# A change to a kernel

A Trainium2 kernel in raw Bass. Each change is traced through the code before it is run; then its result is given, and at the end why.

## The inputs

The reference program's inputs, by name, type and shape:

~~~text
x: float32 [16, 512, 384]
adj: float32 [16, 512, 512]
L0_gnn_Wq: float32 [384, 384]
L0_gnn_bq: float32 [384]
L0_gnn_Wk: float32 [384, 384]
L0_gnn_bk: float32 [384]
L0_gnn_Wv: float32 [384, 384]
L0_gnn_bv: float32 [384]
L0_gnn_beta: float32 []
L1_gnn_Wq: float32 [384, 384]
L1_gnn_Wk: float32 [384, 384]
L1_gnn_Wv: float32 [384, 384]
L1_gnn_bv: float32 [384]
L1_gnn_Wo: float32 [384, 384]
L1_gnn_bo: float32 [384]
~~~

## The kernel

This version passes the check below.

~~~python
from contextlib import ExitStack
import concourse.bass as bass
from concourse import mybir
F32 = mybir.dt.float32
F32R = mybir.dt.float32r
ACT = mybir.ActivationFunctionType
ALU = mybir.AluOpType
AX = mybir.AxisListType
B, N, D, H = 16, 512, 384, 12
HD = D // H
P = 128
NT = N // P
DT = D // P
HC = P // HD
STEPS = DT
TILES = HC * NT
UNITS = 2 * NT
KS = 3 * HD
RING = 4
TRING = 3
SCORE_UNITS = [range(0, 3), range(3, 6), range(6, 9), range(9, 12), range(12, 15), range(15, 16), (), ()]
HEAD_UNITS = [next(u for u, r in enumerate(SCORE_UNITS) if NT * j + NT - 1 in r) for j in range(HC)]
def per_graph(layer):
    kinds = {"scores": H * NT, "qk": 2 * DT, "hT": DT, "v": NT, "post": NT}
    return {**kinds, "zero": DT, "spread": DT} if layer else kinds
def chunk_ahead(c, n):
    return (c + n) // DT, (c + n) % DT
def extras(c, u, layer):
    d1, a1 = chunk_ahead(c, 1)
    d2, a2 = chunk_ahead(c, 2)
    out = [("scores", d1, a1 * TILES + n) for n in SCORE_UNITS[u]]
    out += [("shift", d1, a1 * HC + j) for j in range(HC) if HEAD_UNITS[j] == u]
    if u < 2:
        out += [("qk", d2, 2 * a2 + u)]
    if u == 3 and layer:
        out += [("zero", d2, a2), ("spread", 0, c)]
    if c == 0:
        out += {3: [("stats", 1, 0)], 4: [("post", -1, 0), ("post", -1, 1)], 5: [("relu", 1, 0), ("post", -1, 2), ("post", -1, 3)],
                7: [("hT", 1, i) for i in range(DT)]}.get(u, [])
    if c == 0 and u >= 4:
        out += [("bias", 1, u - 4)]
    if c > 0 and u in (5, 7):
        out += [("v", 1, 2 * (c - 1) + (u - 5) // 2)]
    return out
def opening(layer):
    zero = [[("zero", 1, a)] if layer else [] for a in range(2)]
    out = [("stats", 1, 0), ("relu", 1, 0)] + [("hT", 1, i) for i in range(DT)]
    out += [("qk", 1, 0), ("qk", 1, 1)] + zero[0] + [("bias", 1, i) for i in range(NT)] + [("v", 1, i) for i in range(NT)]
    out += [("qk", 1, 2), ("qk", 1, 3)] + zero[1]
    for j in range(HC):
        out += [("scores", 1, j * NT + t) for t in range(NT)] + [("shift", 1, j)]
    return out
def closing():
    return [("post", -1, i) for i in range(NT)]
def runs(part, d):
    return not (part == "first" and d < 0 or part == "last" and d > 0)
class Ring:
    def __init__(self, layer):
        kinds = per_graph(layer)
        body = [i for c in range(STEPS) for u in range(UNITS) for i in extras(c, u, layer) if i[0] in kinds]
        self.slot, self.before = {}, {}
        last = [None] * RING
        for part, graph in (("opening", -1), ("first", 0), ("middle", 1), ("middle again", 2), ("last", 3), ("closing", 4)):
            items = {"opening": opening(layer), "closing": closing()}.get(part, body)
            for at, (kind, d, i) in enumerate(x for x in items if x[0] in kinds):
                if not runs(part, d):
                    continue
                s = at % RING
                p = last[s]
                self.slot[part, kind, d, i] = s
                self.before[part, kind, d, i] = None if p is None else (p[0], p[1] - graph, p[2])
                last[s] = (kind, graph + d, i)
        for (part, *item), s in self.slot.items():
            if part == "middle again":
                assert self.slot["middle", *item] == s
                assert self.before["middle", *item] == self.before[part, *item]
def layer_program(nc, layer, x_in, adj, wq, wk, wv, wo, bq, bk, bv, bo, beta, x_out, mem):
    scale = float(HD) ** -0.5 if layer == 0 else float(D) ** -0.5
    masked = -(2.0 ** 56)
    ring = Ring(layer)
    kinds = per_graph(layer)
    m = mem
    with ExitStack() as ctx:
        def sem(name):
            return ctx.enter_context(nc.semaphore(f"{name}_{layer}"))
        weights_in, x_loaded, adj_loaded = sem("weights_in"), sem("x_loaded"), sem("adj_loaded")
        res_loaded, stacked, x_stored = sem("res_loaded"), sem("stacked"), sem("x_stored")
        const_set, ident_cleared, beta_done = sem("const_set"), sem("ident_cleared"), sem("beta_done")
        ready = {k: sem(f"{k}_ready") for k in kinds}
        probT_ready, pv_done = sem("probT_ready"), sem("pv_done")
        done = {k: sem(f"{k}_done") for k in kinds}
        shift_step, shift_done, exp_done = sem("shift_step"), sem("shift_done"), sem("exp_done")
        den_done, recip_done = sem("den_done"), sem("recip_done")
        probT_act, probT_dve, hi_done, ksum_done, o_done = (
            sem("probT_act"), sem("probT_dve"), sem("hi_done"), sem("ksum_done"), sem("o_done"))
        stats_done, mv_done, rstd_step, h_done = sem("stats_done"), sem("mv_done"), sem("rstd_step"), sem("h_done")
        mask_done, bias_done, biassum_done = sem("mask_done"), sem("bias_done"), sem("biassum_done")
        res_done = sem("res_done")
        block = ctx.enter_context(nc.Block())
        STACK_DMAS = 6 * HC
        WEIGHTS = 6 if layer else 7
        def nth(kind, b, i):
            return kinds[kind] * b + i + 1
        def bodies(eng, body):
            body("first", 0, 0)
            with eng.Fori(0, (B - 2) // 2) as pair:
                body("middle", pair * 2 + 1, 1)
                body("middle", pair * 2 + 2, 0)
            body("last", B - 1, (B - 1) % 2)
        def slab(par, a, d=0):
            return (par + d + a) % 2
        @block.sync
        def _(sp):
            for dst, src in ((m.wq, wq), (m.wk, wk), (m.wv, wv)) + (((m.wo, wo),) if layer else ()):
                sp.dma_start(dst[:], src.rearrange("(t p) n -> p t n", p=P)).then_inc(weights_in, 16)
            for dst, src in [(m.bvb, bv)] + ([(m.bob, bo)] if layer else []):
                sp.dma_start(dst[:], src.rearrange("(a n) -> a n", a=1).to_broadcast([P, D])).then_inc(weights_in, 16)
            if layer == 0:
                sp.dma_start(m.bq[:], bq).then_inc(weights_in, 16)
                sp.dma_start(m.bk[:], bk).then_inc(weights_in, 16)
                sp.dma_start(m.beta[:], beta.rearrange("(a n) -> a n", a=1).to_broadcast([P, 1])).then_inc(weights_in, 16)
            def load_graph(b, par):
                sp.dma_start(m.xin[:], x_in[b].rearrange("(t p) n -> p t n", p=P)).then_inc(x_loaded, 16)
                sp.dma_start(m.bias[par][:], adj[b].rearrange("(t p) n -> p t n", p=P)).then_inc(adj_loaded, 16)
            def load_residual(b):
                sp.dma_start(m.res[:], x_in[b].rearrange("(t p) n -> p t n", p=P)).then_inc(res_loaded, 16)
            def stack(b, a, to, half):
                sp.wait_ge(done["qk"], nth("qk", b, 2 * a + half))
                dst = (m.qst, m.kst)[half][to]
                for j in range(HC):
                    for g, src in enumerate(((m.qhi, m.qhi, m.qlo), (m.khi, m.klo, m.khi))[half]):
                        sp.dma_start(dst[HD * g:HD * (g + 1), j, :].bitcast(F32),
                                     src[HD * j:HD * (j + 1), :].bitcast(F32)).then_inc(stacked, 16)
            def store(b):
                if layer:
                    sp.wait_ge(done["post"], nth("post", b, NT - 1))
                else:
                    sp.wait_ge(res_done, NT * (b + 1) + 2)
                sp.dma_start(x_out[b].rearrange("(t p) n -> p t n", p=P), m.res[:]).then_inc(x_stored, 16)
            def body(part, b, par):
                for c in range(STEPS):
                    if c == 0 and runs(part, 1):
                        load_graph(b + 1, 1 - par)
                    for u in range(UNITS):
                        for kind, d, i in extras(c, u, layer):
                            if kind == "qk" and runs(part, d):
                                stack(b + d, i // 2, slab(par, i // 2, d), i % 2)
                    if c == 0 and part != "first":
                        store(b - 1)
                    if c == 0:
                        if part != "first":
                            sp.wait_ge(x_stored, 16 * b)
                        load_residual(b)
            load_graph(0, 0)
            for kind, d, i in opening(layer):
                if kind == "qk":
                    stack(0, i // 2, i // 2 % 2, i % 2)
            bodies(sp, body)
            store(B - 1)
            sp.wait_ge(x_stored, 16 * B)
        @block.tensor
        def _(pe):
            def item(part, kind, d, i, b, par):
                g = b + d
                to = m.ring[:, ring.slot[part, kind, d, i], :]
                before = ring.before[part, kind, d, i]
                if before is not None:
                    k0, d0, i0 = before
                    pe.wait_ge(done[k0], nth(k0, b + d0, i0))
                if kind == "hT":
                    pe.wait_ge(h_done, NT * (g + 1))
                    for t in range(NT):
                        last = nc.tensor.transpose(to[:, P * t:P * (t + 1)], m.xin[:, t, P * i:P * (i + 1)], m.ident[:])
                if kind == "qk":
                    pe.wait_ge(done["hT"], nth("hT", g, DT - 1))
                    w, a = (m.wq, m.wk)[i % 2], i // 2
                    for t in range(DT):
                        last = nc.tensor.matmul(to, w[:, t, P * a:P * (a + 1)], m.hT[:, t, :], start=t == 0, stop=t == DT - 1)
                if kind == "v":
                    for t in range(DT):
                        last = nc.tensor.matmul(to[:, 0:D], m.hT[:, t, P * i:P * (i + 1)], m.wv[:, t, :], start=t == 0, stop=t == DT - 1)
                if kind == "scores":
                    a, j, t = i // TILES, i // NT % HC, i % NT
                    if i % TILES == 0:
                        pe.wait_ge(stacked, 16 * STACK_DMAS * (DT * g + a + 1))
                    at = slab(par, a, d)
                    last = nc.tensor.matmul(to, m.qst[at][0:KS, j, P * t:P * (t + 1)], m.kst[at][0:KS, j, :], start=True, stop=True)
                if kind == "zero":
                    pe.wait_ge(ksum_done, DT * g + i + 1)
                    for t in range(NT):
                        last = nc.tensor.matmul(to[:, HC * t:HC * (t + 1)], m.qhi[:, P * t:P * (t + 1)], m.ksum[:], start=True, stop=True)
                if kind == "spread":
                    pe.wait_ge(recip_done, DT * g + i + 1)
                    for t in range(NT):
                        for j in range(HC):
                            last = nc.tensor.matmul(to[HD * j:HD * (j + 1), P * t:P * (t + 1)],
                                                    m.recip[par][:, t, HC * i + j:HC * i + j + 1].to_broadcast([P, HD]),
                                                    m.ident[:], start=True, stop=True)
                if kind == "post":
                    if i == 0:
                        pe.wait_ge(o_done, DT * (g + 1))
                    for t in range(DT):
                        o = m.oT[:, t, P * i:P * (i + 1)]
                        if layer:
                            last = nc.tensor.matmul(to[:, 0:D], o, m.wo[:, t, :], start=t == 0, stop=t == DT - 1)
                        else:
                            last = nc.tensor.transpose(to[:, P * t:P * (t + 1)], o, m.ident[:])
                last.then_inc(ready[kind], 1)
            def pv(s, first, par, c, kt):
                pe.wait_ge(probT_act, UNITS * s + 2 * kt + 2)
                pe.wait_ge(probT_dve, UNITS * s + 2 * kt + 2)
                if kt == 0 and not first:
                    pe.wait_ge(o_done, s)
                for j in range(HC):
                    last = nc.tensor.matmul(m.psO[HD * j:HD * (j + 1), :], m.v[par][:, kt, P * c + HD * j:P * c + HD * (j + 1)],
                                            m.probT[:, kt % 2, j, :], start=kt == 0, stop=kt == NT - 1)
                last.then_inc(pv_done, 1)
            def body(part, b, par):
                for c in range(STEPS):
                    s = DT * b + c
                    opens = part == "first" and c == 0
                    if c == 0:
                        pe.wait_ge(done["v"], nth("v", b, NT - 1))
                    for u in range(UNITS):
                        kt, pair = u // 2, u % 2
                        for kind, d, i in extras(c, u, layer):
                            if kind == "scores" and runs(part, d):
                                item(part, kind, d, i, b, par)
                        for n in range(2):
                            j, use = 2 * pair + n, 2 * u + n
                            if kt == 0:
                                pe.wait_ge(exp_done, TILES * s + NT * (j + 1))
                            if not (opens and use < TRING):
                                pe.wait_ge((probT_dve, probT_act)[n], UNITS * s + u - 1 + n)
                            for t in range(NT):
                                last = nc.tensor.transpose(m.psT[:, (2 * UNITS * c + use) % TRING, P * t:P * (t + 1)],
                                                           m.prob[slab(par, c)][:, j, t, P * kt:P * (kt + 1)], m.ident[:])
                            last.then_inc(probT_ready, 1)
                        if u == 0 and not opens:
                            pv(s - 1, part == "first" and c == 1, par if c else 1 - par, (c - 1) % DT, NT - 1)
                        for kind, d, i in extras(c, u, layer):
                            if kind in kinds and kind != "scores" and runs(part, d):
                                item(part, kind, d, i, b, par)
                        if u in (2, 4, 6):
                            pv(s, opens, par, c, u // 2 - 1)
            pe.wait_ge(const_set, m.consts)
            pe.wait_ge(weights_in, 16 * WEIGHTS)
            for kind, d, i in opening(layer):
                if kind in kinds:
                    item("opening", kind, d, i, -1, 1)
            bodies(pe, body)
            pv(DT * B - 1, False, (B - 1) % 2, DT - 1, NT - 1)
            for kind, d, i in closing():
                item("closing", kind, d, i, B, B % 2)
        @block.vector
        def _(dve):
            def carry(u):
                nc.vector.memset(m.tick[:, u:u + 1], 0.0)
            def item(part, kind, d, i, b, par):
                g = b + d
                if kind in kinds:
                    frm = m.ring[:, ring.slot[part, kind, d, i], :]
                if kind == "scores":
                    a, j, t = i // TILES, i // NT % HC, i % NT
                    nc.vector.tensor_tensor_reduce(out=m.prob[slab(par, a, d)][:, j, t, :], in0=frm, in1=m.bias[(par + d) % 2][:, t, :],
                                                   scale=1.0, scalar=-3.0e38, op0=ALU.add, op1=ALU.max,
                                                   accum_out=m.max[:, t, j:j + 1]).then_inc(done["scores"], 1)
                if kind == "shift":
                    a, j = i // HC, i % HC
                    q = DT * g + a
                    dve.wait_ge(done["scores"], nth("scores", g, NT * i + NT - 1))
                    top, shift = m.max[:, :, j], m.shift[:, :, j]
                    if not (part == "opening"):
                        dve.wait_ge(exp_done, TILES * (q - 1) + NT * (j + 1))
                    if layer == 0:
                        nc.vector.tensor_scalar(shift, top, -scale, None, ALU.mult).then_inc(shift_done, 1)
                    else:
                        n = 2 * (HC * q + j)
                        nc.vector.tensor_scalar(m.topzero[:], top, 0.0, 1.0e30, ALU.is_equal, ALU.mult).then_inc(shift_step, 1)
                        dve.wait_ge(shift_step, n + 1)
                        nc.vector.scalar_tensor_tensor(out=m.mark[:], in0=m.rowsum[slab(par, a, d)][:, :, j], scalar=0.0, in1=m.topzero[:],
                                                       op0=ALU.is_equal, op1=ALU.mult).then_inc(shift_step, 1)
                        dve.wait_ge(shift_step, n + 2)
                        nc.vector.scalar_tensor_tensor(out=shift, in0=top, scalar=-scale, in1=m.mark[:],
                                                       op0=ALU.mult, op1=ALU.subtract).then_inc(shift_done, 1)
                if kind == "zero":
                    dve.wait_ge(ready["zero"], nth("zero", g, i))
                    if i == 0:
                        dve.wait_ge(biassum_done, g + 1)
                    nc.vector.tensor_tensor(m.rowsum[slab(par, i, d)][:], frm[:, 0:TILES].rearrange("p (t j) -> p t j", t=NT),
                                            m.biassum[(par + d) % 2][:].to_broadcast([P, NT, HC]), ALU.add).then_inc(done["zero"], 1)
                if kind == "qk":
                    a = i // 2
                    dve.wait_ge(hi_done, nth("qk", g, i))
                    hi, lo = ((m.qhi, m.qlo), (m.khi, m.klo))[i % 2]
                    b1 = (m.bq, m.bk)[i % 2][:, a:a + 1] if layer == 0 else 0.0
                    if layer and i % 2:
                        nc.vector.tensor_scalar(m.ksum[:], m.headmask[:], m.ksum1[:], None, ALU.mult).then_inc(ksum_done, 1)
                    nc.vector.scalar_tensor_tensor(out=lo[:], in0=frm, scalar=b1, in1=hi[:].bitcast(F32),
                                                   op0=ALU.add, op1=ALU.subtract).then_inc(done["qk"], 1)
                if kind == "v":
                    dve.wait_ge(ready["v"], nth("v", g, i))
                    nc.vector.tensor_tensor(m.v[(par + d) % 2][:, i, :], frm[:, 0:D], m.bvb[:], ALU.add).then_inc(done["v"], 1)
                if kind == "stats":
                    dve.wait_ge(x_loaded, 16 * (g + 1))
                    for t in range(NT):
                        nc.vector.bn_stats(m.stats[:, t, :], m.xin[:, t, :]).then_inc(stats_done, 1)
                    if part != "opening":
                        dve.wait_ge(h_done, NT * g)
                    dve.wait_ge(stats_done, NT * (g + 1))
                    carry(UNITS)
                    for t in range(NT):
                        nc.vector.bn_aggr(m.mv[:, t, :], m.stats[:, t, :]).then_inc(mv_done, 1)
                if kind == "bias":
                    bias = m.bias[(par + d) % 2][:, i, :]
                    n = NT * g + i
                    if i == 0:
                        dve.wait_ge(adj_loaded, 16 * (g + 1))
                    if layer == 0:
                        if not (part == "opening" and i == 0):
                            dve.wait_ge(bias_done, n)
                        nc.vector.tensor_scalar(m.mask[:], bias, 0.0, masked, ALU.is_le, ALU.mult).then_inc(mask_done, 1)
                        dve.wait_ge(mask_done, n + 1)
                        nc.vector.scalar_tensor_tensor(out=bias, in0=bias, scalar=m.betas[:], in1=m.mask[:],
                                                       op0=ALU.mult, op1=ALU.add).then_inc(bias_done, 1)
                    else:
                        nc.vector.tensor_scalar(bias, bias, 2.0 / scale, None, ALU.mult).then_inc(bias_done, 1)
                        if i == NT - 1:
                            dve.wait_ge(bias_done, n + 1)
                            nc.vector.tensor_reduce(m.biassum[(par + d) % 2][:], m.bias[(par + d) % 2][:], AX.X,
                                                    ALU.add).then_inc(biassum_done, 1)
                if kind == "post":
                    dve.wait_ge(ready["post"], nth("post", g, i))
                    if layer:
                        if i == 0:
                            dve.wait_ge(res_done, g + 1)
                        nc.vector.tensor_tensor(m.res[:, i, :], frm[:, 0:D], m.res[:, i, :], ALU.add).then_inc(done["post"], 1)
                    else:
                        dve.wait_ge(res_done, NT * g + i + 1)
                        nc.vector.tensor_tensor(m.onorm[:, i % 2, :].rearrange("p (h e) -> p h e", h=H),
                                                frm[:, 0:D].rearrange("p (h e) -> p h e", h=H),
                                                m.recip[(par + d) % 2][:, i, :].rearrange("p (h o) -> p h o", o=1).to_broadcast([P, H, HD]),
                                                ALU.mult).then_inc(done["post"], 1)
            def o_out(s, c):
                dve.wait_ge(pv_done, NT * (s + 1))
                dve.wait_ge(done["spread"], s + 1)
                nc.vector.tensor_tensor(m.oT[:, c, :], m.psO[:], m.rspread[:], ALU.mult).then_inc(o_done, 1)
            def body(part, b, par):
                for c in range(STEPS):
                    s = DT * b + c
                    opens = part == "first" and c == 0
                    for u in range(UNITS):
                        kt, pair = u // 2, u % 2
                        todo = [x for x in extras(c, u, layer) if runs(part, x[1])]
                        tiles = [x for x in todo if x[0] == "scores"]
                        if tiles:
                            _, d, i = tiles[-1]
                            if tiles[0][2] == 0:
                                dve.wait_ge(bias_done, NT * (b + d + 1))
                            dve.wait_ge(ready["scores"], nth("scores", b + d, i))
                            carry(u)
                        for kind, d, i in tiles:
                            item(part, kind, d, i, b, par)
                        if u == 0:
                            dve.wait_ge(exp_done, TILES * (s + 1))
                            if not opens:
                                dve.wait_ge(recip_done, s)
                            nc.vector.tensor_scalar(m.den[:], m.sums[slab(par, c)][:], 1.0e-30, None, ALU.add).then_inc(den_done, 1)
                            dve.wait_ge(den_done, s + 1)
                            nc.vector.reciprocal(m.recip[par][:, :, HC * c:HC * (c + 1)], m.den[:]).then_inc(recip_done, 1)
                        if u == 0 and layer and not opens:
                            o_out(s - 1, (c - 1) % DT)
                        dve.wait_ge(probT_ready, 2 * UNITS * s + 2 * u + 2)
                        if not (opens and kt < 2):
                            dve.wait_ge(pv_done, NT * s + kt - 1)
                        nc.vector.tensor_copy(m.probT[:, kt % 2, 2 * pair + 1, :],
                                              m.psT[:, (2 * UNITS * c + 2 * u + 1) % TRING, :]).then_inc(probT_dve, 1)
                        for kind, d, i in todo:
                            if kind != "scores":
                                item(part, kind, d, i, b, par)
            dve.wait_ge(weights_in, 16 * WEIGHTS)
            dve.wait_ge(const_set, m.consts)
            if layer == 0:
                nc.vector.tensor_scalar(m.betas[:], m.beta[:], 1.0 / scale, None, ALU.mult).then_inc(beta_done, 1)
                dve.wait_ge(beta_done, 1)
            for kind, d, i in opening(layer):
                if kind == "zero" and i == 0:
                    continue
                if kind == "scores":
                    if i == 0:
                        dve.wait_ge(bias_done, NT)
                    dve.wait_ge(ready["scores"], nth("scores", 0, i))
                item("opening", kind, d, i, -1, 1)
                if kind == "bias" and i == NT - 1 and layer:
                    item("opening", "zero", 1, 0, -1, 1)
            bodies(dve, body)
            if layer:
                o_out(DT * B - 1, DT - 1)
            for kind, d, i in closing():
                item("closing", kind, d, i, B, B % 2)
        @block.scalar
        def _(act):
            def item(part, kind, d, i, b, par):
                g = b + d
                if kind in kinds:
                    frm = m.ring[:, ring.slot[part, kind, d, i], :]
                if kind == "shift":
                    a, j = i // HC, i % HC
                    q = DT * g + a
                    at = slab(par, a, d)
                    act.wait_ge(shift_done, HC * q + j + 1)
                    if j == 0 and not (part == "opening" or part == "first" and a <= 1 and d == 0):
                        act.wait_ge(den_done, q - 1)
                    for t in range(NT):
                        tile = m.prob[at][:, j, t, :]
                        nc.scalar.activation(tile, tile, ACT.Exp, bias=m.shift[:, t, j:j + 1], scale=scale,
                                             accum_out=m.sums[at][:, t, j:j + 1]).then_inc(exp_done, 1)
                if kind == "relu":
                    act.wait_ge(rstd_step, 4 * (g + 1))
                    for t in range(NT):
                        nc.scalar.activation(m.xin[:, t, :], m.xin[:, t, :], ACT.Relu, bias=m.nmr[:, t:t + 1],
                                             scale=m.rstd[:, t:t + 1]).then_inc(h_done, 1)
                if kind == "hT":
                    act.wait_ge(ready["hT"], nth("hT", g, i))
                    nc.scalar.activation(m.hT[:, i, :], frm, ACT.Copy).then_inc(done["hT"], 1)
                if kind == "qk":
                    act.wait_ge(ready["qk"], nth("qk", g, i))
                    a = i // 2
                    if not (part == "opening" and a == 0):
                        act.wait_ge(stacked, 16 * STACK_DMAS * (DT * g + a))
                    if layer == 0:
                        nc.scalar.activation((m.qhi, m.khi)[i % 2][:], frm, ACT.Identity,
                                             bias=(m.bq, m.bk)[i % 2][:, a:a + 1]).then_inc(hi_done, 1)
                    elif i % 2 == 0:
                        nc.scalar.activation(m.qhi[:], frm, ACT.Copy).then_inc(hi_done, 1)
                    else:
                        nc.scalar.activation(m.khi[:], frm, ACT.Copy, accum_out=m.ksum1[:]).then_inc(hi_done, 1)
                if kind == "spread":
                    act.wait_ge(ready["spread"], nth("spread", g, i))
                    if not (part == "first" and i == 0):
                        act.wait_ge(o_done, DT * g + i)
                    nc.scalar.activation(m.rspread[:], frm, ACT.Copy).then_inc(done["spread"], 1)
            def o_out(s, c):
                act.wait_ge(pv_done, NT * (s + 1))
                nc.scalar.activation(m.oT[:, c, :], m.psO[:], ACT.Copy).then_inc(o_done, 1)
            def body(part, b, par):
                for c in range(STEPS):
                    s = DT * b + c
                    opens = part == "first" and c == 0
                    for u in range(UNITS):
                        kt, pair = u // 2, u % 2
                        act.wait_ge(probT_ready, 2 * UNITS * s + 2 * u + 1)
                        if not (opens and kt < 2):
                            act.wait_ge(pv_done, NT * s + kt - 1)
                        nc.scalar.activation(m.probT[:, kt % 2, 2 * pair, :],
                                             m.psT[:, (2 * UNITS * c + 2 * u) % TRING, :], ACT.Copy).then_inc(probT_act, 1)
                        if u == 0 and layer == 0 and not opens:
                            o_out(s - 1, (c - 1) % DT)
                        for kind, d, i in extras(c, u, layer):
                            if runs(part, d):
                                item(part, kind, d, i, b, par)
            act.wait_ge(weights_in, 16 * WEIGHTS)
            for kind, d, i in opening(layer):
                item("opening", kind, d, i, -1, 1)
            bodies(act, body)
            if layer == 0:
                o_out(DT * B - 1, DT - 1)
        @block.gpsimd
        def _(pool):
            def item(part, kind, d, i, b, par):
                g = b + d
                if kind == "relu":
                    n = 4 * g
                    pool.wait_ge(mv_done, NT * (g + 1))
                    if part != "opening":
                        pool.wait_ge(h_done, NT * g)
                    nc.gpsimd.tensor_tensor(m.veps[:], m.mv[:, :, 1], m.eps[:], ALU.add).then_inc(rstd_step, 1)
                    pool.wait_ge(rstd_step, n + 1)
                    nc.gpsimd.tensor_tensor(m.rstd[:], m.veps[:], m.neghalf[:], ALU.pow).then_inc(rstd_step, 1)
                    pool.wait_ge(rstd_step, n + 2)
                    nc.gpsimd.tensor_tensor(m.meanr[:], m.mv[:, :, 0], m.rstd[:], ALU.mult).then_inc(rstd_step, 1)
                    pool.wait_ge(rstd_step, n + 3)
                    nc.gpsimd.tensor_tensor(m.nmr[:], m.meanr[:], m.negone[:], ALU.mult).then_inc(rstd_step, 1)
                if kind == "post" and layer == 0:
                    if i == 0:
                        pool.wait_ge(res_loaded, 16 * (g + 1))
                    pool.wait_ge(done["post"], nth("post", g, i))
                    nc.gpsimd.tensor_tensor(m.res[:, i, :], m.res[:, i, :], m.onorm[:, i % 2, :], ALU.add).then_inc(res_done, 1)
            def body(part, b, par):
                for c in range(STEPS):
                    for u in range(UNITS):
                        for kind, d, i in extras(c, u, layer):
                            if runs(part, d):
                                item(part, kind, d, i, b, par)
                    if c == DT - 1 and layer:
                        pool.wait_ge(res_loaded, 16 * (b + 1))
                        nc.gpsimd.tensor_tensor(m.res[:], m.res[:], m.bob[:].rearrange("p (a n) -> p a n", a=1).to_broadcast([P, NT, D]),
                                                ALU.add).then_inc(res_done, 1)
            if layer == 0:
                nc.gpsimd.memset(m.onorm[:], 0.0).then_inc(res_done, 2)
            nc.gpsimd.memset(m.neghalf[:], -0.5).then_inc(const_set, 1)
            nc.gpsimd.memset(m.negone[:], -1.0).then_inc(const_set, 1)
            nc.gpsimd.memset(m.eps[:], 1e-5).then_inc(const_set, 1)
            nc.gpsimd.memset(m.ident[:], 0.0).then_inc(ident_cleared, 1)
            nc.gpsimd.memset(m.headmask[:], 1.0).then_inc(ident_cleared, 1)
            pool.wait_ge(ident_cleared, 2)
            nc.gpsimd.affine_select(out=m.ident[:], in_=m.ident[:], compare_op=ALU.not_equal, fill=1.0, base=0,
                                    pattern=[[-1, P]], channel_multiplier=1).then_inc(const_set, 1)
            nc.gpsimd.affine_select(out=m.headmask[:], in_=m.headmask[:], compare_op=ALU.is_ge, fill=0.0, base=0,
                                    pattern=[[-HD, HC]], channel_multiplier=1).then_inc(ident_cleared, 1)
            pool.wait_ge(ident_cleared, 3)
            nc.gpsimd.affine_select(out=m.headmask[:], in_=m.headmask[:], compare_op=ALU.is_ge, fill=0.0, base=HD - 1,
                                    pattern=[[HD, HC]], channel_multiplier=-1).then_inc(const_set, 1)
            pool.wait_ge(const_set, m.consts)
            if layer:
                pool.wait_ge(weights_in, 16 * WEIGHTS)
            for kind, d, i in opening(layer):
                item("opening", kind, d, i, -1, 1)
            bodies(pool, body)
            for kind, d, i in closing():
                item("closing", kind, d, i, B, B % 2)
class Memory:
    def __init__(self, nc, ctx):
        def sb(name, shape, dt=F32):
            return ctx.enter_context(nc.sbuf_tensor(name, shape, dt))
        def ps(name, shape):
            return ctx.enter_context(nc.psum_tensor(name, shape, F32))
        self.consts = 5
        self.wq, self.wk, self.wv, self.wo = (sb(n, [P, DT, D]) for n in ("wq", "wk", "wv", "wo"))
        self.bq, self.bk = sb("bq", [P, DT]), sb("bk", [P, DT])
        self.bvb, self.bob = sb("bvb", [P, D]), sb("bob", [P, D])
        self.beta, self.betas = sb("beta", [P, 1]), sb("betas", [P, 1])
        self.ident, self.headmask = sb("ident", [P, P]), sb("headmask", [P, HC])
        self.neghalf, self.negone, self.eps = (sb(n, [P, NT]) for n in ("neghalf", "negone", "eps"))
        self.xin, self.res = sb("xin", [P, NT, D]), sb("res", [P, NT, D])
        self.stats, self.mv = sb("stats", [P, NT, 6]), sb("mv", [P, NT, 2])
        self.veps, self.rstd, self.meanr, self.nmr = (sb(n, [P, NT]) for n in ("veps", "rstd", "meanr", "nmr"))
        self.hT = sb("hT", [P, DT, N])
        self.qhi, self.qlo, self.khi, self.klo = (sb(n, [P, N], F32R) for n in ("qhi", "qlo", "khi", "klo"))
        self.qst = [sb(f"qst{a}", [P, HC, N], F32R) for a in range(2)]
        self.kst = [sb(f"kst{a}", [P, HC, N], F32R) for a in range(2)]
        self.v = [sb(f"v{i}", [P, NT, D]) for i in range(2)]
        self.bias = [sb(f"bias{i}", [P, NT, N]) for i in range(2)]
        self.biassum = [sb(f"biassum{i}", [P, NT, 1]) for i in range(2)]
        self.mask = sb("mask", [P, N])
        self.prob = [sb(f"prob{i}", [P, HC, NT, N]) for i in range(2)]
        self.probT = sb("probT", [P, 2, HC, N])
        self.max, self.shift = sb("max", [P, NT, HC]), sb("shift", [P, NT, HC])
        self.topzero, self.mark = sb("topzero", [P, NT]), sb("mark", [P, NT])
        self.rowsum = [sb(f"rowsum{i}", [P, NT, HC]) for i in range(2)]
        self.sums = [sb(f"sums{i}", [P, NT, HC]) for i in range(2)]
        self.den = sb("den", [P, NT, HC])
        self.recip = [sb(f"recip{i}", [P, NT, H]) for i in range(2)]
        self.rspread = sb("rspread", [P, N])
        self.ksum1, self.ksum = sb("ksum1", [P, 1]), sb("ksum", [P, HC], F32R)
        self.tick = sb("tick", [P, UNITS + 1])
        self.oT, self.onorm = sb("oT", [P, DT, N]), sb("onorm", [P, 2, D])
        self.psT = ps("psT", [P, TRING, N])
        self.psO = ps("psO", [P, N])
        self.ring = ps("ring", [P, RING, N])
def two_attention_layers(nc: bass.Bass, x, adj, wq0, bq0, wk0, bk0, wv0, bv0, beta0, wq1, wk1, wv1, bv1, wo1, bo1, out):
    x1 = nc.dram_tensor("x_between", [B, N, D], F32, kind="Internal").ap()
    with ExitStack() as ctx:
        mem = Memory(nc, ctx)
        layer_program(nc, 0, x, adj, wq0, wk0, wv0, None, bq0, bk0, bv0, None, beta0, x1, mem)
        layer_program(nc, 1, x1, adj, wq1, wk1, wv1, wo1, None, None, bv1, bo1, None, out, mem)
def kernel(x, adj, L0_gnn_Wq, L0_gnn_bq, L0_gnn_Wk, L0_gnn_bk, L0_gnn_Wv, L0_gnn_bv, L0_gnn_beta,
           L1_gnn_Wq, L1_gnn_Wk, L1_gnn_Wv, L1_gnn_bv, L1_gnn_Wo, L1_gnn_bo):
    import numpy as _np
    import concourse.bacc as _bacc
    from concourse import mybir as _mybir
    from concourse.bass_utils import run_bass_kernel_spmd as _run
    def columns(a):
        return _np.asarray(a).reshape(-1, 128).T
    ins = {
        "x": x, "adj": adj,
        "wq0": L0_gnn_Wq, "bq0": columns(L0_gnn_bq), "wk0": L0_gnn_Wk, "bk0": columns(L0_gnn_bk),
        "wv0": L0_gnn_Wv, "bv0": L0_gnn_bv, "beta0": _np.asarray(L0_gnn_beta).reshape(1),
        "wq1": _np.asarray(L1_gnn_Wq).T, "wk1": _np.asarray(L1_gnn_Wk).T, "wv1": _np.asarray(L1_gnn_Wv).T,
        "bv1": L1_gnn_bv, "wo1": _np.asarray(L1_gnn_Wo).T, "bo1": L1_gnn_bo,
    }
    nc = _bacc.Bacc("TRN2", target_bir_lowering=False, num_devices=1)
    arrays, args = {}, []
    for name, a in ins.items():
        a = _np.ascontiguousarray(a)
        arrays[f"in_{name}"] = a
        args.append(nc.dram_tensor(f"in_{name}", a.shape, _mybir.dt.from_np(a.dtype), kind="ExternalInput").ap())
    out = nc.dram_tensor("out_x", (16, 512, 384), _mybir.dt.float32, kind="ExternalOutput").ap()
    two_attention_layers(nc, *args, out)
    r = _run(nc, [arrays], core_ids=[0])
    return r.results[0]["out_x"]
~~~

## The check

Each version is built for the chip and then run in the instruction-level simulator with its race detector on. The run must end, and the outputs must be finite and agree with the reference within bounds. A version can fail by a data race, a semaphore race, a deadlock, NaN or inf, wrong values, a read of memory that it has not written, or a refusal by the build. The simulator fills memory that was never written with NaN and refuses most reads of bytes that still belong to an earlier tile. The race detector takes semaphore waits and drains, with what follows from them, as order. Queue order serves between TensorE's matmuls and transposes, except in the row-tile case below; on another engine it does not order a compute instruction's write after an earlier compute instruction's read, whatever the distance. It also counts as data races, when nothing orders them, two engines on one PSUM bank and 32-partition quadrant, reads included; two matmuls from different row tiles of one tiling mode into one bank and quadrant; and two Pool instructions in which different Q7 cores both read or both write the same 16 partitions, the cores being counted from each operand's start partition. A wait on an engine's compute instruction covers its earlier compute instructions. Most reads of SBUF or PSUM bytes last written under another tensor's name are refused, padding included.

## Change 1, to the kernel above

~~~diff
--- before.py
+++ after.py
@@ -19,6 +19,7 @@
 RING = 4
 TRING = 3
 SCORE_UNITS = [range(0, 3), range(3, 6), range(6, 9), range(9, 12), range(12, 15), range(15, 16), (), ()]
+EXP_UNITS = [(), (), range(0, 3), range(3, 6), range(6, 9), range(9, 12), range(12, 14), range(14, 16)]
 HEAD_UNITS = [next(u for u, r in enumerate(SCORE_UNITS) if NT * j + NT - 1 in r) for j in range(HC)]
 def per_graph(layer):
     kinds = {"scores": H * NT, "qk": 2 * DT, "hT": DT, "v": NT, "post": NT}
@@ -32,16 +33,22 @@
     out += [("shift", d1, a1 * HC + j) for j in range(HC) if HEAD_UNITS[j] == u]
     if u < 2:
         out += [("qk", d2, 2 * a2 + u)]
-    if u == 3 and layer:
-        out += [("zero", d2, a2), ("spread", 0, c)]
+    if u == 5 and layer:
+        out += [("zero", d2, a2)]
+    if u == 6 and layer:
+        out += [("spread", 0, c)]
     if c == 0:
-        out += {3: [("stats", 1, 0)], 4: [("post", -1, 0), ("post", -1, 1)], 5: [("relu", 1, 0), ("post", -1, 2), ("post", -1, 3)],
+        out += {3: [("stats", 1, 0)], 5: [("relu", 1, 0), ("post", -1, 0), ("post", -1, 1)], 6: [("post", -1, 2), ("post", -1, 3)],
                 7: [("hT", 1, i) for i in range(DT)]}.get(u, [])
     if c == 0 and u >= 4:
         out += [("bias", 1, u - 4)]
-    if c > 0 and u in (5, 7):
-        out += [("v", 1, 2 * (c - 1) + (u - 5) // 2)]
+    if c > 0 and u in (4, 6):
+        out += [("v", 1, 2 * (c - 1) + (u - 4) // 2)]
     return out
+def late(c, u, layer):
+    before = extras(c, u - 1, layer) if u else extras(c - 1, UNITS - 1, layer) if c else []
+    assert not (u == UNITS - 1 and c == STEPS - 1 and [x for x in extras(c, u, layer) if x[0] in per_graph(layer)])
+    return [x for x in before if x[0] in per_graph(layer) and x[0] != "scores"]
 def opening(layer):
     zero = [[("zero", 1, a)] if layer else [] for a in range(2)]
     out = [("stats", 1, 0), ("relu", 1, 0)] + [("hT", 1, i) for i in range(DT)]
@@ -84,7 +91,8 @@
         def sem(name):
             return ctx.enter_context(nc.semaphore(f"{name}_{layer}"))
         weights_in, x_loaded, adj_loaded = sem("weights_in"), sem("x_loaded"), sem("adj_loaded")
-        res_loaded, stacked, x_stored = sem("res_loaded"), sem("stacked"), sem("x_stored")
+        res_loaded, x_stored = sem("res_loaded"), sem("x_stored")
+        stacked = (sem("stacked_q"), sem("stacked_k"))
         const_set, ident_cleared, beta_done = sem("const_set"), sem("ident_cleared"), sem("beta_done")
         ready = {k: sem(f"{k}_ready") for k in kinds}
         probT_ready, pv_done = sem("probT_ready"), sem("pv_done")
@@ -97,7 +105,7 @@
         mask_done, bias_done, biassum_done = sem("mask_done"), sem("bias_done"), sem("biassum_done")
         res_done = sem("res_done")
         block = ctx.enter_context(nc.Block())
-        STACK_DMAS = 6 * HC
+        STACK_DMAS = 3 * HC
         WEIGHTS = 6 if layer else 7
         def nth(kind, b, i):
             return kinds[kind] * b + i + 1
@@ -119,45 +127,23 @@
                 sp.dma_start(m.bq[:], bq).then_inc(weights_in, 16)
                 sp.dma_start(m.bk[:], bk).then_inc(weights_in, 16)
                 sp.dma_start(m.beta[:], beta.rearrange("(a n) -> a n", a=1).to_broadcast([P, 1])).then_inc(weights_in, 16)
-            def load_graph(b, par):
-                sp.dma_start(m.xin[:], x_in[b].rearrange("(t p) n -> p t n", p=P)).then_inc(x_loaded, 16)
-                sp.dma_start(m.bias[par][:], adj[b].rearrange("(t p) n -> p t n", p=P)).then_inc(adj_loaded, 16)
-            def load_residual(b):
-                sp.dma_start(m.res[:], x_in[b].rearrange("(t p) n -> p t n", p=P)).then_inc(res_loaded, 16)
             def stack(b, a, to, half):
                 sp.wait_ge(done["qk"], nth("qk", b, 2 * a + half))
                 dst = (m.qst, m.kst)[half][to]
                 for j in range(HC):
                     for g, src in enumerate(((m.qhi, m.qhi, m.qlo), (m.khi, m.klo, m.khi))[half]):
                         sp.dma_start(dst[HD * g:HD * (g + 1), j, :].bitcast(F32),
-                                     src[HD * j:HD * (j + 1), :].bitcast(F32)).then_inc(stacked, 16)
-            def store(b):
-                if layer:
-                    sp.wait_ge(done["post"], nth("post", b, NT - 1))
-                else:
-                    sp.wait_ge(res_done, NT * (b + 1) + 2)
-                sp.dma_start(x_out[b].rearrange("(t p) n -> p t n", p=P), m.res[:]).then_inc(x_stored, 16)
+                                     src[HD * j:HD * (j + 1), :].bitcast(F32)).then_inc(stacked[half], 16)
             def body(part, b, par):
                 for c in range(STEPS):
-                    if c == 0 and runs(part, 1):
-                        load_graph(b + 1, 1 - par)
                     for u in range(UNITS):
                         for kind, d, i in extras(c, u, layer):
                             if kind == "qk" and runs(part, d):
                                 stack(b + d, i // 2, slab(par, i // 2, d), i % 2)
-                    if c == 0 and part != "first":
-                        store(b - 1)
-                    if c == 0:
-                        if part != "first":
-                            sp.wait_ge(x_stored, 16 * b)
-                        load_residual(b)
-            load_graph(0, 0)
             for kind, d, i in opening(layer):
                 if kind == "qk":
                     stack(0, i // 2, i // 2 % 2, i % 2)
             bodies(sp, body)
-            store(B - 1)
-            sp.wait_ge(x_stored, 16 * B)
         @block.tensor
         def _(pe):
             def item(part, kind, d, i, b, par):
@@ -182,7 +168,8 @@
                 if kind == "scores":
                     a, j, t = i // TILES, i // NT % HC, i % NT
                     if i % TILES == 0:
-                        pe.wait_ge(stacked, 16 * STACK_DMAS * (DT * g + a + 1))
+                        for half in range(2):
+                            pe.wait_ge(stacked[half], 16 * STACK_DMAS * (DT * g + a + 1))
                     at = slab(par, a, d)
                     last = nc.tensor.matmul(to, m.qst[at][0:KS, j, P * t:P * (t + 1)], m.kst[at][0:KS, j, :], start=True, stop=True)
                 if kind == "zero":
@@ -359,7 +346,7 @@
                                 dve.wait_ge(bias_done, NT * (b + d + 1))
                             dve.wait_ge(ready["scores"], nth("scores", b + d, i))
                             carry(u)
-                        for kind, d, i in tiles:
+                        for kind, d, i in tiles + [x for x in late(c, u, layer) if runs(part, x[1])]:
                             item(part, kind, d, i, b, par)
                         if u == 0:
                             dve.wait_ge(exp_done, TILES * (s + 1))
@@ -376,7 +363,7 @@
                         nc.vector.tensor_copy(m.probT[:, kt % 2, 2 * pair + 1, :],
                                               m.psT[:, (2 * UNITS * c + 2 * u + 1) % TRING, :]).then_inc(probT_dve, 1)
                         for kind, d, i in todo:
-                            if kind != "scores":
+                            if kind not in kinds:
                                 item(part, kind, d, i, b, par)
             dve.wait_ge(weights_in, 16 * WEIGHTS)
             dve.wait_ge(const_set, m.consts)
@@ -404,17 +391,17 @@
                 g = b + d
                 if kind in kinds:
                     frm = m.ring[:, ring.slot[part, kind, d, i], :]
-                if kind == "shift":
-                    a, j = i // HC, i % HC
+                if kind == "exp":
+                    a, j, t = i // TILES, i // NT % HC, i % NT
                     q = DT * g + a
                     at = slab(par, a, d)
-                    act.wait_ge(shift_done, HC * q + j + 1)
-                    if j == 0 and not (part == "opening" or part == "first" and a <= 1 and d == 0):
+                    if t == 0:
+                        act.wait_ge(shift_done, HC * q + j + 1)
+                    if i % TILES == 0 and not (part == "opening" or part == "first" and a <= 1 and d == 0):
                         act.wait_ge(den_done, q - 1)
-                    for t in range(NT):
-                        tile = m.prob[at][:, j, t, :]
-                        nc.scalar.activation(tile, tile, ACT.Exp, bias=m.shift[:, t, j:j + 1], scale=scale,
-                                             accum_out=m.sums[at][:, t, j:j + 1]).then_inc(exp_done, 1)
+                    tile = m.prob[at][:, j, t, :]
+                    nc.scalar.activation(tile, tile, ACT.Exp, bias=m.shift[:, t, j:j + 1], scale=scale,
+                                         accum_out=m.sums[at][:, t, j:j + 1]).then_inc(exp_done, 1)
                 if kind == "relu":
                     act.wait_ge(rstd_step, 4 * (g + 1))
                     for t in range(NT):
@@ -427,7 +414,7 @@
                     act.wait_ge(ready["qk"], nth("qk", g, i))
                     a = i // 2
                     if not (part == "opening" and a == 0):
-                        act.wait_ge(stacked, 16 * STACK_DMAS * (DT * g + a))
+                        act.wait_ge(stacked[i % 2], 16 * STACK_DMAS * (DT * g + a))
                     if layer == 0:
                         nc.scalar.activation((m.qhi, m.khi)[i % 2][:], frm, ACT.Identity,
                                              bias=(m.bq, m.bk)[i % 2][:, a:a + 1]).then_inc(hi_done, 1)
@@ -449,6 +436,9 @@
                     opens = part == "first" and c == 0
                     for u in range(UNITS):
                         kt, pair = u // 2, u % 2
+                        for kind, d, i in late(c, u, layer):
+                            if runs(part, d):
+                                item(part, kind, d, i, b, par)
                         act.wait_ge(probT_ready, 2 * UNITS * s + 2 * u + 1)
                         if not (opens and kt < 2):
                             act.wait_ge(pv_done, NT * s + kt - 1)
@@ -456,17 +446,37 @@
                                              m.psT[:, (2 * UNITS * c + 2 * u) % TRING, :], ACT.Copy).then_inc(probT_act, 1)
                         if u == 0 and layer == 0 and not opens:
                             o_out(s - 1, (c - 1) % DT)
+                        d, a = chunk_ahead(c, 1)
+                        for n in EXP_UNITS[u] if runs(part, d) else ():
+                            item(part, "exp", d, a * TILES + n, b, par)
                         for kind, d, i in extras(c, u, layer):
-                            if runs(part, d):
+                            if kind not in kinds and runs(part, d):
                                 item(part, kind, d, i, b, par)
             act.wait_ge(weights_in, 16 * WEIGHTS)
             for kind, d, i in opening(layer):
                 item("opening", kind, d, i, -1, 1)
+                if kind == "shift":
+                    for t in range(NT):
+                        item("opening", "exp", d, i * NT + t, -1, 1)
             bodies(act, body)
             if layer == 0:
                 o_out(DT * B - 1, DT - 1)
         @block.gpsimd
         def _(pool):
+            def carry(u):
+                nc.gpsimd.tensor_tensor(m.tock[:, u:u + 1], m.negone[:, 0:1], m.negone[:, 0:1], ALU.mult)
+            def load_graph(b, par):
+                pool.dma_start(m.xin[:], x_in[b].rearrange("(t p) n -> p t n", p=P)).then_inc(x_loaded, 16)
+                pool.dma_start(m.bias[par][:], adj[b].rearrange("(t p) n -> p t n", p=P)).then_inc(adj_loaded, 16)
+            def load_residual(b):
+                pool.dma_start(m.res[:], x_in[b].rearrange("(t p) n -> p t n", p=P)).then_inc(res_loaded, 16)
+            def store(b):
+                if layer:
+                    pool.wait_ge(done["post"], nth("post", b, NT - 1))
+                else:
+                    pool.wait_ge(res_done, NT * (b + 1) + 2)
+                carry(1)
+                pool.dma_start(x_out[b].rearrange("(t p) n -> p t n", p=P), m.res[:]).then_inc(x_stored, 16)
             def item(part, kind, d, i, b, par):
                 g = b + d
                 if kind == "relu":
@@ -487,11 +497,24 @@
                     pool.wait_ge(done["post"], nth("post", g, i))
                     nc.gpsimd.tensor_tensor(m.res[:, i, :], m.res[:, i, :], m.onorm[:, i % 2, :], ALU.add).then_inc(res_done, 1)
             def body(part, b, par):
+                if runs(part, 1):
+                    pool.wait_ge(done["hT"], nth("hT", b, DT - 1))
+                    pool.wait_ge(bias_done, NT * (b + 1))
+                    if part != "first":
+                        pool.wait_ge(done["scores"], H * NT * b)
+                    carry(0)
+                    load_graph(b + 1, 1 - par)
                 for c in range(STEPS):
                     for u in range(UNITS):
                         for kind, d, i in extras(c, u, layer):
                             if runs(part, d):
                                 item(part, kind, d, i, b, par)
+                    if c == 0:
+                        if part != "first":
+                            store(b - 1)
+                            pool.wait_ge(x_stored, 16 * b)
+                            carry(2)
+                        load_residual(b)
                     if c == DT - 1 and layer:
                         pool.wait_ge(res_loaded, 16 * (b + 1))
                         nc.gpsimd.tensor_tensor(m.res[:], m.res[:], m.bob[:].rearrange("p (a n) -> p a n", a=1).to_broadcast([P, NT, D]),
@@ -512,6 +535,7 @@
             nc.gpsimd.affine_select(out=m.headmask[:], in_=m.headmask[:], compare_op=ALU.is_ge, fill=0.0, base=HD - 1,
                                     pattern=[[HD, HC]], channel_multiplier=-1).then_inc(const_set, 1)
             pool.wait_ge(const_set, m.consts)
+            load_graph(0, 0)
             if layer:
                 pool.wait_ge(weights_in, 16 * WEIGHTS)
             for kind, d, i in opening(layer):
@@ -519,6 +543,8 @@
             bodies(pool, body)
             for kind, d, i in closing():
                 item("closing", kind, d, i, B, B % 2)
+            store(B - 1)
+            pool.wait_ge(x_stored, 16 * B)
 class Memory:
     def __init__(self, nc, ctx):
         def sb(name, shape, dt=F32):
@@ -553,7 +579,7 @@
         self.recip = [sb(f"recip{i}", [P, NT, H]) for i in range(2)]
         self.rspread = sb("rspread", [P, N])
         self.ksum1, self.ksum = sb("ksum1", [P, 1]), sb("ksum", [P, HC], F32R)
-        self.tick = sb("tick", [P, UNITS + 1])
+        self.tick, self.tock = sb("tick", [P, UNITS + 1]), sb("tock", [P, 3])
         self.oT, self.onorm = sb("oT", [P, DT, N]), sb("onorm", [P, 2, D])
         self.psT = ps("psT", [P, TRING, N])
         self.psO = ps("psO", [P, N])
~~~

### Trace

1. The diff in order.
 - `EXP_UNITS`: schedule of the 16 exp tiles.
 - `extras`: layer-1 `zero` to u=5, `spread` to u=6; `post` to u=5,6; `v` to u=4,6.
 - `late`: items using the PSUM ring, scores apart, are evacuated one unit after PE issues them.
 - `stacked` becomes two semaphores, 3*HC = 12 DMAs per chunk each.
 - Sync loses graph loads, residual load and store; Pool gains them, with `carry` and three waits before a graph load.
 - PE waits on both `stacked` halves before scores.
 - DVE drains scores, then late items, then copies probT.
 - ACT runs late items, copies probT, runs single-tile `exp`, then `relu`.
 - `tock` [P,3] is new.

2. Does the new exp order outrun the shifts? `HEAD_UNITS` is 1, 2, 3, 5. Head 0 exps start at u=2, head 1 (tile 4) at u=3, head 2 (tile 8) at u=4, head 3 (tile 12) at u=6. Each follows its shift's unit and waits `shift_done, HC*q+j+1` at t=0; t=1..3 follow on ACT. All 16 tiles are listed once. The opening adds NT tiles per head, so `exp_done` is 16 before step 0. In the last body c=2 has d=1 and is skipped, ending at 768.

3. Can `sums`, `shift` or `prob` be overwritten early? For q=2, exp tile 0 waits `den_done` 1, the reader of chunk 0's slab. The next `shift` write waits `exp_done, TILES*(q-1)+NT*(j+1)`. Chunk c+1's prob slab was last read by PE transposes in step c-1; DVE writes after `ready["scores"]` from PE instructions behind those transposes. PE waits for all heads of chunk c at kt=0, from exps in step c-1. Ordered.

4. Does the late drain deadlock the four-slot ring? Layer 1, c=0: s0 s1 s2 q0 | s3 s4 s5 q1 | s6 s7 s8 | s9 s10 s11 | s12 s13 s14 | s15 zero p0 p1 | spread p2 p3 | h0 h1 h2.
 - s5 needs s2, not q0, so DVE's u=1 wait is satisfiable. s9 needs q1, drained late at u=2.
 - At u=6 p2 needs zero and p3 needs p0; DVE drains both before its u=6 copy, and PE has already issued the u=6 transposes.
 - At u=7 h1 needs spread, which ACT drains before its probT wait; h2 needs p2, drained by DVE at u=7.
 - At c=1,u=0 s0 needs p3, s1 needs h0 and s2 needs h1. ACT drains hT first, without DVE. No cycle.

5. The body boundary. `at` restarts at 0 in each part. Layer 1 has 71 items: index 68 is zero, 69 spread, 70 v, 67 s15. The next s0, s1, s2, qk need 68, 69, 70, 67, all drained by u=7. Layer 0 has 65: index 64 is v, slot 0, drained at u=7. The assertion in `late` holds, since c=2,u=7 has no ring item. Parts that skip items take the last real user of the slot from `last[s]`.

6. psT waits against late items. PE at unit u waits for DVE copies through u-2 and ACT's through u-1. ACT's copy at u-1 follows exps of u-2, whose shifts are from u-3 or earlier, and late items PE issued at u-2. DVE's qk at u waits `hi_done` from ACT's late part of u. Every edge points back.

7. Do two `stacked` semaphores cover the sources? Chunk k's q DMAs read qhi and qlo, its k DMAs khi and klo. ACT rewrites qhi after `stacked[0] >= 192*k`, khi after `stacked[1] >= 192*k`; DVE rewrites lo after `hi_done`. The next chunk's DMAs follow those waits, so no early completion can fill a threshold PE awaits. Destination slabs were read by scores one step earlier, ahead of the qk matmul behind `done["qk"]`. This matters because the Trainium skill's DMA page says overlapping transfers may fill a shared count out of order.

8. `zero` at u=5 still reads qhi and ksum. The next qhi write waits for `ready["qk"]` of PE's following step, behind `zero`. The next ksum write waits `hi_done` of the k half, after that. Rowsum written at u=6 is read by a shift next step after a `done["scores"]` wait on a later DVE instruction. Its slab's previous reader was in step c-1, covered by the wait for step c's shift-fed exps.

9. `spread` at u=6: ACT waits `o_done` s before rewriting rspread; `o_out(s)` at next u=0 waits `done["spread"] >= s+1`. Posts end at c=0,u=6, while oT[:,0] is rewritten only after the pv of c=1,u=0. `v` lacks its own hT wait, but the qk at c=1,u=0 has waited on all three.

10. Graph loads on Pool. xin: the wait on `done["hT"]` of graph b covers PE transposes, hence relu and stats. bias[1-par]: `done["scores"] >= 48*b` covers graph b-1's readers and, behind them, its biassum reduction; b=0 has no prior reader in this layer. `bias_done` 4*(b+1) is already due from body b-1. DVE needs the load at c=0,u=3 (stats), and none of Pool's three waits lies beyond that. The load's counts were consumed before the next load.

11. Residual and store. Layer 0 body b: adds finish, store waits `res_done` 4b+2, then `x_stored` 16*b, then the load. Layer 1 store waits for the fourth post, drained at u=7; nothing awaits Pool there, as relu came earlier. The c=2 addition waits `res_loaded`. Layer 0's u=7 post 2 needs the post 0 addition, queued behind relu, whose stats ran at u=3. B stores are drained by the final 16*B wait before layer 1 reads `x_between`.

12. `carry` on Pool: SBUF fp32 operands starting at partition 0, so cores match; `negone` is awaited through `const_set`; nothing reads `tock`. Between writes of one column, waits on later Pool work (`rstd_step`, `res_done`, or post completion after `res_done`) intervene. The DMAs do not transpose, so the Pool queue may issue them. `tock` adds 12 bytes; large tensors total about 205,700 bytes and small ones under 2 KiB, some 5 KiB or more below about 208 KiB.

13. The riskiest new access is Pool's overwrite of bias[1-par] at the body start, closed by `pool.wait_ge(done["scores"], H * NT * b)`. The tightest progress edge is hT against the c=1,u=0 scores, closed by ACT's late loop standing before its probT wait. No fault was found; residual risk is a register-indexed DMA from Pool. A pass is expected.

Verdict before the run: it passes the check (chance of passing: 84 in 100).

### Result

The version passed the check.

## Why change 1 passed

A near version failed with a data race:

~~~text
RaceCondition: Single-core race (core 0)
READ(xin) without proper synchronization with prior op WRITE(xin) that updates x_loaded_0 to 32, but this READ only waited on x_loaded_0 >= 16. The prior op is SDMA packets on SWDGE queue 0 (qPoolDynamic) engines 0,1,2,3,4,5,6,7,8,9,10,11,12,13,14,15 (#2 on engine 0).
Prior Instruction I-5411 :  PL DMACopy out=[dt.float32@xin_set:[[1536, 128], [384, 4], [1, 384]]] in=[dt.float32@in_x_set+196608:[[384, 128], [49152, 4], [1, 384]]] queue=qPoolDynamic mode=Copy oob_is_err=True cce_op=AluOpType.bypass single_packet=False ant_dge_precooked=False  update:S[x_loaded_0]+=16
[cut]
~~~

From that version to this one:

~~~diff
--- before.py
+++ after.py
@@ -39,5 +39,5 @@
         out += [("spread", 0, c)]
     if c == 0:
-        out += {3: [("stats", 1, 0)], 4: [("post", -1, 0), ("post", -1, 1)], 5: [("relu", 1, 0), ("post", -1, 2), ("post", -1, 3)],
+        out += {3: [("stats", 1, 0)], 5: [("relu", 1, 0), ("post", -1, 0), ("post", -1, 1)], 6: [("post", -1, 2), ("post", -1, 3)],
                 7: [("hT", 1, i) for i in range(DT)]}.get(u, [])
     if c == 0 and u >= 4:
@@ -464,4 +464,6 @@
         @block.gpsimd
         def _(pool):
+            def carry(u):
+                nc.gpsimd.tensor_tensor(m.tock[:, u:u + 1], m.negone[:, 0:1], m.negone[:, 0:1], ALU.mult)
             def load_graph(b, par):
                 pool.dma_start(m.xin[:], x_in[b].rearrange("(t p) n -> p t n", p=P)).then_inc(x_loaded, 16)
@@ -474,4 +476,5 @@
                 else:
                     pool.wait_ge(res_done, NT * (b + 1) + 2)
+                carry(1)
                 pool.dma_start(x_out[b].rearrange("(t p) n -> p t n", p=P), m.res[:]).then_inc(x_stored, 16)
             def item(part, kind, d, i, b, par):
@@ -496,4 +499,9 @@
             def body(part, b, par):
                 if runs(part, 1):
+                    pool.wait_ge(done["hT"], nth("hT", b, DT - 1))
+                    pool.wait_ge(bias_done, NT * (b + 1))
+                    if part != "first":
+                        pool.wait_ge(done["scores"], H * NT * b)
+                    carry(0)
                     load_graph(b + 1, 1 - par)
                 for c in range(STEPS):
@@ -506,4 +514,5 @@
                             store(b - 1)
                             pool.wait_ge(x_stored, 16 * b)
+                            carry(2)
                         load_residual(b)
                     if c == DT - 1 and layer:
@@ -571,5 +580,5 @@
         self.rspread = sb("rspread", [P, N])
         self.ksum1, self.ksum = sb("ksum1", [P, 1]), sb("ksum", [P, HC], F32R)
-        self.tick = sb("tick", [P, UNITS + 1])
+        self.tick, self.tock = sb("tick", [P, UNITS + 1]), sb("tock", [P, 3])
         self.oT, self.onorm = sb("oT", [P, DT, N]), sb("onorm", [P, 2, D])
         self.psT = ps("psT", [P, TRING, N])
~~~

The graph loads moved from the sync queue to Pool. On the sync queue, `stack` stood before every `load_graph` except the first, which overwrites nothing still being read, and waited on `done["qk"]`. Since the qk matmuls follow `done["hT"]`, that wait also covered the readers of `xin`. Pool has no such step.

The near version issued `load_graph(b + 1, 1 - par)` at the body's start with no wait. In layer 0, Pool's last wait on `xin` readers came from the opening relu item: `mv_done`, which covers `bn_stats` only. The ACT relu and PE transposes of graph 0 still read `xin`. The message names I-5411, the load from offset +196608 (512*384, graph 1), which takes `x_loaded_0` to 32, against a read covered only by 16. It does not name the reader; a relu or a transpose is likely.

This version first runs `pool.wait_ge(done["hT"], nth("hT", b, DT - 1))`. ACT drains the third transpose group only after PE wrote it, so all reads of that graph's `xin` are past. The same hunk guards `m.bias[1 - par]` with `done["scores"]` at `H * NT * b`, which no printed run tests alone.

The rule comes from the message and the check's terms: an overwriting DMA needs an ordering path (waits or drains, with what follows from them) from the earlier compute readers. A missing one is a real overwrite hazard on a chip, not run there.

The trace in hindsight. The forecast was right. Step 10 decided it: it closes `xin` with `done["hT"]`, the line whose absence the near run punishes, and `bias[1-par]` with 48*b. Step 13 ranks the bias overwrite riskiest, while the printed failure is on `xin`.

Step 12's sizes hold: the tensors of 512 bytes or more per partition sum to 205,312 and the two `recip` tensors add 384, which gives 205,696. The remaining small ones sum to 868, together 206,564, which leaves about 6,200 below about 212,800.

The ring tables (71 and 65 items, indices 67 to 70), 192 per stacked chunk and the final `exp_done` of 768 recount correctly. The pass settles, for build and simulator, step 13's doubt about the "register-indexed DMA from Pool" and the deadlock questions of steps 4 and 6.

To carry over. When a DMA moves to another engine's queue, list the waits that stood ahead of it on the old queue and find, for each overwritten buffer, a wait on the new queue that covers every earlier reader, not only the first one.
